# A change to a kernel

A Trainium2 kernel in raw Bass. Each change is traced through the code before it is run; then its result is given, and at the end why.

## The inputs

From the reference program:

~~~python
kernel_name = 'mk_prb_d1_jaxref_r4_11a083'
~~~

The reference program's inputs, by name, type and shape:

~~~text
L0_attn_x: float32 [16, 1024, 256]
L0_attn_Wk: float32 [256, 256]
L0_attn_bk: float32 [256]
L0_attn_Wv: float32 [256, 256]
L0_attn_bv: float32 [256]
L0_attn_Wq: float32 [256, 256]
L0_attn_bq: float32 [256]
L0_attn_Wkp: float32 [256, 256]
L0_attn_bkp: float32 [256]
L0_attn_Wqp: float32 [256, 256]
L0_attn_bqp: float32 [256]
L0_attn_phase_scale: float32 [256]
L0_attn_ln_g: float32 [256]
L0_attn_ln_b: float32 [256]
L0_attn_Wo: float32 [256, 256]
L0_attn_bo: float32 [256]
L0_ffn_Wr: float32 [8, 256]
L0_ffn_Wqkv: float32 [8, 256, 384]
L0_ffn_Wo: float32 [8, 128, 256]
~~~

## The kernel

This version passes the check below. Parts that the changes do not touch are left out, as marked.

~~~python
from contextlib import ExitStack
import numpy as np
import concourse.bass as bass
import concourse.mybir as mybir
F32 = mybir.dt.float32
F32R = mybir.dt.float32r
BF16 = mybir.dt.bfloat16
I32 = mybir.dt.int32
I16 = mybir.dt.int16
U32 = mybir.dt.uint32
ALU = mybir.AluOpType
ACT = mybir.ActivationFunctionType
AX = mybir.AxisListType
P = 128
NB, SEQ, D = 16, 1024, 256
NTOK = NB * SEQ
CH = 64
FC = D // P
HALF = 512
TPH = HALF // P
TPB = SEQ // P
UNITS = NB * (SEQ // HALF) * FC
PAIRS = UNITS - 4
HALVES = UNITS // 2
E, HP, ROT = 8, 128, 64
RH = ROT // 2
K = SEQ // 8
GROW = D + 3 * RH
QW = 3 * HP + 1
EPS = 1e-5
TWO_PI = float(2 * np.pi)
ROUND = float(1.5 * 2 ** 23)
MASKED = -1e30
SCALE = float(HP) ** -0.5
EXPERT_UNITS = NB * E
def build(nc, x, Wk, bk, Wv, bv, Wq, bq, Wkp, bkp, Wqp, bqp, phase_scale, ln_g, ln_b, Wo, bo, Wr, Wqkv, Wfo,
          rope, out):
    with ExitStack() as ctx:
        def sb(name, shape, dt=F32):
            return ctx.enter_context(nc.sbuf_tensor(name, shape, dt))
        def sem(name):
            return ctx.enter_context(nc.semaphore(name))
        xn_rows = nc.dram_tensor("xn_rows", [NTOK, GROW], F32, kind="Internal").ap()
        logit_rows = nc.dram_tensor("logit_rows", [2, NB, E, SEQ], F32, kind="Internal").ap()
# ... lines 45 to 52 left out
        w_nat = sb("w_nat", [P, 6, 2, D])
# ... lines 54 to 71 left out
        const_row = sb("const_row", [P, D])
        x_sb = sb("x_sb", [P, 2, TPB, D])
        row_area = sb("row_area", [P, max(2 * TPB * GROW, E * 2 * QW)])
        xn_sb = row_area[:, 0:2 * TPB * GROW].rearrange("p (s t w) -> p s t w", s=2, t=TPB)
        w_qkv = row_area[:, 0:E * 2 * QW].rearrange("p (e h j) -> p e h j", e=E, h=2)
        base_sb = sb("base_sb", [P, 2, TPB, D])
        xn_hi = sb("xn_hi", [P, 2, FC, HALF], F32R)
        xn_lo = sb("xn_lo", [P, 2, FC, HALF], F32R)
        bn = sb("bn", [P, 2, 2, 6])
        mv = sb("mv", [P, 2, 2, 2])
        ve = sb("ve", [P, 2, 2])
        neg_mean = sb("neg_mean", [P, 2, 2])
# ... lines 84 to 92 left out
        retr_sq = sb("retr_sq", [P, 2, FC, HALF])
        proj = sb("proj", [P, 2, TPH, D + 2])
        m_sq = sb("m_sq", [P, TPH])
        var2 = sb("var2", [P, TPH])
        var2e = sb("var2e", [P, 2, TPH])
        rstd2 = sb("rstd2", [P, 2, TPH])
        lg_sb = sb("lg_sb", [2 * E, 2, HALF])
        lg = x_sb[:, 0, 0:4, :].rearrange("p t d -> p (t d)")
        gate = x_sb[:, 0, 4:8, :].rearrange("p t d -> p (t d)")
        gate2 = x_sb[:, 1, 0:4, :].rearrange("p t d -> p (t d)")
        rank_key = x_sb[:, 1, 4:8, :].rearrange("p t d -> p (t d)")
        back_i = base_sb[:, 0, 0:4, :].rearrange("p t d -> p (t d)").bitcast(I32)
        back = base_sb[:, 0, 4:8, :].rearrange("p t d -> p (t d)")
        top8 = sb("top8", [P, 2, 8])
        picked = sb("picked", [P, K])
# ... lines 108 to 129 left out
        ps = [ctx.enter_context(nc.psum_tensor(f"bank{i}", [P, 512], F32)) for i in range(8)]
        w_in, vec_in, bo_in, wr_in, rope_in, ffn_in, wfo_in = [sem(n) for n in
            ("w_in", "vec_in", "bo_in", "wr_in", "rope_in", "ffn_in", "wfo_in")]
        pool_set, dve_set = sem("pool_set"), sem("dve_set")
        dve_passed, pool_passed = sem("dve_passed"), sem("pool_passed")
        wt_mm, wt_done, vec_mm, vec_done, fold_mm, fold_done, w_hi_done, split_done = [sem(n) for n in
            ("wt_mm", "wt_done", "vec_mm", "vec_done", "fold_mm", "fold_done",
             "w_hi_done", "split_done")]
        x_in = [[sem(f"x_in{slot}_{i}") for i in range(TPB // 2)] for slot in range(2)]
        xn_out = [sem("xn_out0"), sem("xn_out1")]
        lg_out = [sem("lg_out0"), sem("lg_out1")]
        out_out = [sem("out_out0"), sem("out_out1")]
        (bn_done, mv_done, ve_done, rstd_done, shift_done, xn_done, tp_mm, stage_done, hi_done, lo_done, lg_mm, lg_copied,
         k_mm, q_mm, v_mm,
         tanh_done, whole_done, frac_done, abs_done, trig_done, bound_done, memory_done, turned_done, retr_done,
         square_done, proj_mm, proj_done, msq_done, var_done, var2e_done, rstd2_done, final_done, base1_done,
         base_done) = [sem(n) for n in (
            "bn_done", "mv_done", "ve_done", "rstd_done", "shift_done", "xn_done", "tp_mm", "stage_done", "hi_done", "lo_done",
            "lg_mm", "lg_copied",
            "k_mm", "q_mm", "v_mm", "tanh_done", "whole_done", "frac_done", "abs_done", "trig_done", "bound_done",
            "memory_done", "turned_done", "retr_done", "square_done", "proj_mm", "proj_done", "msq_done",
            "var_done", "var2e_done", "rstd2_done", "final_done", "base1_done", "base_done")]
        lg_in, exp_done, gate_step, top_step, ids_mm, ids_done, row_base_set, wr_col_done = [sem(n) for n in (
            "lg_in", "exp_done", "gate_step", "top_step", "ids_mm", "ids_done", "row_base_set",
# ... lines 154 to 162 left out
        block = ctx.enter_context(nc.Block())
        def wait(eng, s, count):
            if not isinstance(count, int) or count > 0:
                eng.wait_ge(s, count)
        def settle(eng, passed):
            eng.sem_inc(passed, 1)
        def run_steps(eng, step):
            for s in range(-4, 8):
                step(s // 8, s % 8, s)
            with eng.Fori(1, UNITS // 8 - 1) as k:
                for m in range(8):
                    step(k, m, None)
            for s in range(UNITS - 8, UNITS + 7):
                step(s // 8, s % 8, s)
        def has(s, lo, hi):
            return s is None or lo <= s < hi
        def run_expert_steps(eng, step):
            for i in range(-3, 4):
                step(i // 4, i % 4, i)
            with eng.Fori(1, EXPERT_UNITS // 4 - 1) as k:
                for m in range(4):
                    step(k, m, None)
            for i in range(EXPERT_UNITS - 4, EXPERT_UNITS + 3):
                step(i // 4, i % 4, i)
# ... lines 187 to 190 left out
        @block.sync
        def _(sp):
            def load_x(b, slot, i):
                sp.dma_start(x_sb[:, slot, 2 * i:2 * i + 2], x_tiles[b][:, 2 * i:2 * i + 2]
                             ).then_inc(x_in[slot][i], 16)
            for i in range(TPB // 2):
                load_x(0, 0, i)
# ... lines 198 to 202 left out
            sp.dma_start(wr_nat[:, :], Wr).then_inc(wr_in, 16)
            for slot in range(2):
                sp.dma_start(xn_sb[:, slot, :, D:GROW], rope.rearrange("(t p) d -> p t d", p=P)
                             ).then_inc(rope_in, 16)
            for i in range(TPB // 2):
                load_x(1, 1, i)
            def step(k, m, s):
                b = 2 * k + m // 4
                slot = (m // 4) % 2
                if m % 4 == 1 and has(s, 0, UNITS):
                    sp.wait_ge(xn_done, 8 * b + 8)
                    if s is not None and s < 4:
                        sp.wait_ge(rope_in, 32)
                    sp.dma_start(xn_tiles[b], xn_sb[:, slot]).then_inc(xn_out[slot], 16)
                if m % 2 == 1 and has(s, 1, UNITS):
                    half = m // 2 % 2
# ... lines 219 to 226 left out
                if m % 2 == 1 and has(s, 7, UNITS + 7):
                    h_b, j = 2 * k + (m - 7) // 4, ((m - 7) // 2) % 2
                    sp.wait_ge(final_done, 4 * (4 * k + (m - 7) // 2) + 4)
                    sp.dma_start(out_tiles[h_b][:, TPH * j:TPH * j + TPH, :],
                                 base_sb[:, ((m - 7) // 4) % 2, TPH * j:TPH * j + TPH, :]).then_inc(out_out[j], 16)
            run_steps(sp, step)
            for half in range(2):
                sp.wait_ge(lg_out[half], 32 * NB)
            sp.wait_ge(base_done, UNITS)
            for part, place in enumerate((lg, gate)):
                sp.dma_start(place, logit_rows[part].rearrange("b e t -> (b e) t")).then_inc(lg_in, 16)
# ... lines 238 to 247 left out
        def _(pe):
# ... lines 249 to 286 left out
            K_BANK, Q_BANK, TP_BANK, LG_BANK = ps[0], ps[1], ps[4], ps[5]
            def step(k, m, s):
                u = 8 * k + m
                b = 2 * k + m // 4
                j, f = (m // 2) % 2, m % 2
                slot = (m // 4) % 2
                if has(s, 0, UNITS):
                    wait(pe, lo_done, u - m % 2 + 2)
# ... lines 295 to 315 left out
                if has(s, 4, UNITS + 4):
                    h, mh = 4 * k + (m - (4 if first else 5)) // 2, ((m - (4 if first else 5)) // 2) % 2
                    wait(pe, square_done, 2 * h + 2)
                    for t in range(0, 2) if first else range(2, 4):
                        bank = ps[6 + t % 2]
                        wait(pe, proj_done, 4 * h + t - 1)
                        for c in range(2):
                            pe.matmul(bank[:, 0:D + 1], retr[:, mh, c, t * P:(t + 1) * P], wo_c[:, c, :],
                                      start=(c == 0), stop=(c == 1))
                        for c in range(2):
                            mm = pe.matmul(bank[:, D + 1:D + 2], retr_sq[:, mh, c, t * P:(t + 1) * P],
                                           ones[:, 0:1], start=(c == 0), stop=(c == 1))
                        mm.then_inc(proj_mm, 1)
# ... lines 329 to 336 left out
            pe.wait_ge(top_step, 64)
            pe.wait_ge(proj_done, 4 * HALVES)
            pe.transpose(ps[0][:, 0:P], picked[:, :], ident[:, :]).then_inc(ids_mm, 1)
            pe.wait_ge(ids_done, 1)
            pe.wait_ge(wfo_in, 16)
            pe.wait_ge(ffn_in, 16 * E)
            pe.wait_ge(wr_col_done, 1)
            def expert_step(k, m, i):
                n = 4 * k + m
                if has(i, 0, EXPERT_UNITS):
# ... lines 347 to 383 left out
        @block.scalar
        def _(act):
            nc.scalar.preload_act_table_set("silu_and_others")
            for n in range(4):
# ... lines 388 to 396 left out
            for n in range(2):
                act.wait_ge(fold_mm, n + 1)
                nc.scalar.activation(w_split[:, n, :, 0, :], ps[n][:, :].rearrange("p (c d) -> p c d", c=2),
                                     ACT.Copy).then_inc(w_hi_done, 1)
            def step(k, m, s):
                u = 8 * k + m
                b = 2 * k + m // 4
                f, slot = m % 2, (m // 4) % 2
                q, mq = u - 1, (m - 1) % 8
                if has(s, -3, PAIRS + 1):
                    qslot = (mq // 4 + 1) % 2
                    if mq % 4 == 0:
                        wait(act, xn_out[qslot], 16 * (k + ((m - 1) // 4 + 1) // 2))
                        wait(act, base1_done, 4 * (2 * k + (m - 1) // 4))
                    wait(act, shift_done, q + 5)
                    for t in range(2):
                        nc.scalar.activation(xn_sb[:, qslot, 2 * (mq % 4) + t, 0:D],
                                             x_sb[:, qslot, 2 * (mq % 4) + t, :], ACT.Identity,
                                             bias=shift[:, mq % 2, t:t + 1], scale=rstd[:, mq % 2, t:t + 1]
                                             ).then_inc(xn_done, 1)
                if has(s, 0, UNITS):
                    wait(act, frac_done, u - 1)
                    for n, (bank, ready) in enumerate(((ps[0], k_mm), (ps[1], q_mm))):
                        act.wait_ge(ready, u + 1)
# ... lines 421 to 424 left out
                    wait(act, proj_mm, 4 * (4 * k + (m - 2) // 2) - 4)
                    r = ((m - 2) // 2) % 2
                    nc.scalar.activation(retr_sq[:, r, f, :], retr[:, r, f, :], ACT.Square
                                         ).then_inc(square_done, 1)
                if has(s, 1, UNITS + 1):
                    p = (m - 1) % 2
                    wait(act, frac_done, u)
                    wait(act, turned_done, u - 2)
                    nc.scalar.activation(frac_abs[:, :, :], frac[:, p], ACT.Abs).then_inc(abs_done, 1)
                    nc.scalar.activation(trig[:, p, 1], frac[:, p], ACT.Sin, scale=TWO_PI).then_inc(trig_done, 1)
                    wait(act, abs_done, u)
                    nc.scalar.activation(trig[:, p, 0], frac_abs[:, :, :], ACT.Sin, scale=-TWO_PI,
                                         bias=halfpi[:, 0:1]).then_inc(trig_done, 1)
                first = m % 2 == 0
                if has(s, 4, UNITS + 4):
                    h, mh = 4 * k + (m - (4 if first else 5)) // 2, ((m - (4 if first else 5)) // 2) % 2
                    wait(act, final_done, 4 * h - 4)
                    for t in range(0, 2) if first else range(2, 4):
                        wait(act, proj_mm, 4 * h + t + 1)
                        nc.scalar.activation(proj[:, mh, t, :], ps[6 + t % 2][:, 0:D + 2], ACT.Copy
                                             ).then_inc(proj_done, 1)
                if m % 2 == 0 and has(s, 0, UNITS):
                    wait(act, lg_mm, 4 * k + m // 2 + 1)
                    wait(act, lg_out[m // 2 % 2], 32 * b)
                    nc.scalar.activation(lg_sb[:, m // 2 % 2, :], ps[5][0:2 * E, :], ACT.Copy
                                         ).then_inc(lg_copied, 1)
                if has(s, -3, PAIRS + 1):
                    wait(act, tp_mm, q + 5)
                    wait(act, lo_done, q + 3)
                    both = ps[4][:, :].rearrange("p (c d) -> p c d", c=2)
                    nc.scalar.activation(xn_stage[:, mq % 2], both, ACT.Copy).then_inc(stage_done, 1)
                    nc.scalar.activation(xn_hi[:, mq // 2 % 2, :, mq % 2 * D:(mq % 2 + 1) * D], both, ACT.Copy
                                         ).then_inc(hi_done, 1)
            run_steps(act, step)
            nc.scalar.preload_act_table_set("exp_and_others")
            act.wait_ge(gate_step, 1)
            nc.scalar.activation(gate, lg, ACT.Exp, scale=-1.0).then_inc(exp_done, 1)
            def expert_step(k, m, i):
                n = 4 * k + m
                if has(i, 0, EXPERT_UNITS):
                    wait(act, qkv_mm, n + 1)
                    nc.scalar.activation(qkv[:, m, :], ps[1][:, 0:QW], ACT.Copy).then_inc(qkv_done, 1)
                if has(i, -1, EXPERT_UNITS - 1):
                    wait(act, xg_mm, n + 2)
                    nc.scalar.activation(xg_t[:, (m + 1) % 2], ps[0][:, 0:D].rearrange("p (c k) -> p c k", c=2),
                                         ACT.Copy).then_inc(xgt_done, 1)
                if has(i, 1, EXPERT_UNITS + 1):
                    wait(act, qkt_mm, n)
                    nc.scalar.activation(qk_t[:, (m - 1) % 2], ps[2][:, 0:2 * K].rearrange("p (t k) -> p t k", t=2),
                                         ACT.Copy).then_inc(qkt_done, 1)
                if has(i, 2, EXPERT_UNITS + 2):
                    wait(act, probt_mm, n - 1)
                    nc.scalar.activation(probs_t[:, m % 2, :], ps[4][:, 0:K], ACT.Copy).then_inc(probt_done, 1)
                if has(i, 1, EXPERT_UNITS + 1):
                    mp = (m - 1) % 4
                    wait(act, max_done, n)
                    nc.scalar.activation(probs[:, mp % 2, :], ps[3][:, 0:K], ACT.Exp, scale=SCALE,
                                         bias=neg_max[:, mp % 2:mp % 2 + 1], accum_out=row_sum[:, mp:mp + 1]
                                         ).then_inc(prob_done, 1)
                    wait(act, qkv_done, n)
                    nc.scalar.activation(gate_e[:, mp:mp + 1], qkv[:, mp, 3 * HP:QW], ACT.Exp, scale=-1.0
                                         ).then_inc(gate_done, 1)
                if has(i, 2, EXPERT_UNITS + 2):
                    wait(act, av_mm, n - 1)
                    nc.scalar.activation(av_t[:, m % 2, :], ps[5][:, 0:K], ACT.Copy).then_inc(av_done, 1)
            act.wait_ge(ids_done, 1)
            run_expert_steps(act, expert_step)
        @block.vector
        def _(dve):
            nc.vector.memset(ones[:, :], 1.0).then_inc(dve_set, 1)
            nc.vector.memset(mean_w[:, :], 1.0 / D).then_inc(dve_set, 1)
            nc.vector.memset(halfpi[:, :], float(np.pi / 2))
            nc.vector.memset(power[:, :], -0.5)
            nc.vector.memset(restart[:, :], 1.0).then_inc(bn_done, 1)
            nc.vector.memset(wo_c[:, :, D:D + 1], 1.0)
            dve.wait_ge(bn_done, 1)
            nc.vector.memset(restart[:, :].rearrange("p (n c) -> p n c", c=CH)[:, :, 0:1], 0.0
                             ).then_inc(bn_done, 1)
            dve.wait_ge(vec_done, 1)
            dve.wait_ge(wt_done, 4)
            dve.wait_ge(dve_set, 2)
            for c in range(2):
                nc.vector.tensor_scalar(wo_g[:, c, :], w_tr[:, 3, c, :], vec[:, 6, c:c + 1], None, ALU.mult
                                        ).then_inc(dve_set, 1)
            nc.vector.tensor_scalar(turns[:, :], vec[:, 5, :], 1.0 / TWO_PI, None, ALU.mult)
            for c in range(2):
                nc.vector.tensor_scalar(lnb_cols[:, c, :], ones[:, :], vec[:, 7, c:c + 1], None, ALU.mult
                                        ).then_inc(dve_set, 1)
            def as_f32(ap):
                return ap.bitcast(F32)
            dve.wait_ge(vec_done, 2)
            nc.vector.tensor_copy(w_split[:, 2, :, 0, :], w_tr[:, 2]).then_inc(split_done, 1)
            nc.vector.tensor_copy(wr_split[:, :, 0, :], wr_t[:, :, :]).then_inc(split_done, 1)
            dve.wait_ge(split_done, 2)
            nc.vector.tensor_tensor(w_split[:, 2, :, 1, :], w_tr[:, 2], as_f32(w_split[:, 2, :, 0, :]), ALU.subtract
                                    ).then_inc(split_done, 1)
            nc.vector.tensor_tensor(wr_split[:, :, 1, :], wr_t[:, :, :], as_f32(wr_split[:, :, 0, :]), ALU.subtract
                                    ).then_inc(split_done, 1)
            for n in range(2):
                dve.wait_ge(w_hi_done, n + 1)
                nc.vector.tensor_tensor(w_split[:, n, :, 1, :], ps[n][:, :].rearrange("p (c d) -> p c d", c=2),
                                        as_f32(w_split[:, n, :, 0, :]), ALU.subtract).then_inc(split_done, 1)
            dve.wait_ge(fold_mm, 3)
            nc.vector.tensor_tensor(kq_bias[:, :, :], ps[2][:, 0:4].rearrange("p (n c) -> p n c", n=2),
                                    vec[:, 2:4, :], ALU.add).then_inc(fold_done, 1)
            dve.wait_ge(fold_mm, 4)
            nc.vector.tensor_tensor(wo_c[:, :, 0:D], wo_g[:, :, :],
                                    ps[3][:, 0:D].unsqueeze(1).to_broadcast([P, 2, D]), ALU.subtract
                                    ).then_inc(fold_done, 1)
            dve.wait_ge(fold_mm, 5)
            nc.vector.tensor_copy(const_row[:, :], ps[6][:, 0:D]).then_inc(fold_done, 1)
            dve.wait_ge(fold_done, 3)
            BN0 = 2
            def step(k, m, s):
                u = 8 * k + m
                f = m % 2
                has_pair, has_unit, had_unit = has(s, -4, PAIRS), has(s, 0, UNITS), has(s, 1, UNITS + 1)
                has_stats = m % 2 == 0 and has(s, 6, UNITS + 5)
                has_final = m % 2 == 1 and has(s, 7, UNITS + 6)
                slot = (m // 4 + 1) % 2
                both = tanhs[:, m % 2].rearrange("p n t -> p (n t)")
                if has_unit:
                    wait(dve, tanh_done, 2 * u + 2)
                    nc.vector.tensor_scalar(whole[:, :], both, turns[:, f:f + 1], ROUND, ALU.mult, ALU.add
                                            ).then_inc(whole_done, 1)
                if has_pair:
                    wait(dve, x_in[slot][m % 4], 16 * (k + (m // 4 + 1) // 2) + 16)
                    nc.vector.bn_stats(bn[:, m % 2, 0, :], x_sb[:, slot, 2 * (m % 4), :]).then_inc(bn_done, 1)
                if has_unit:
                    wait(dve, trig_done, 2 * u - 2)
                    dve.wait_ge(whole_done, u + 1)
                    nc.vector.scalar_tensor_tensor(
                        out=frac[:, m % 2].rearrange("p n t -> p (n t)"), in0=both, scalar=turns[:, f:f + 1],
                        in1=whole[:, :].bitcast(I16).rearrange("p (t w) -> p t w", w=2)[:, :, 0],
                        op0=ALU.mult, op1=ALU.subtract).then_inc(frac_done, 1)
                if has_pair:
                    nc.vector.bn_stats(bn[:, m % 2, 1, :], x_sb[:, slot, 2 * (m % 4) + 1, :]).then_inc(bn_done, 1)
                p, mr = (m - 1) % 2, ((m - 1) // 2) % 2
                if had_unit:
                    wait(dve, v_mm, u)
                    wait(dve, trig_done, 2 * u)
                    nc.vector.scalar_tensor_tensor(
                        out=bound[:, :, :], in0=ps[2 + p][:, :].unsqueeze(1).to_broadcast([P, 2, HALF]),
                        scalar=vec[:, 4, p:p + 1], in1=trig[:, p, :, 0, :], op0=ALU.add, op1=ALU.mult
                    ).then_inc(bound_done, 1)
                if has_pair:
                    wait(dve, shift_done, u + 3)
                    dve.wait_ge(bn_done, BN0 + 2 * u + 10)
                    settle(dve, dve_passed)
                    for t in range(2):
                        nc.vector.bn_aggr(mv[:, m % 2, t, :], bn[:, m % 2, t, :]).then_inc(mv_done, 1)
                if had_unit:
                    wait(dve, bound_done, u)
                    nc.vector.tensor_tensor_scan(memory[:, :, :].rearrange("p n t -> p (n t)"), restart[:, :],
                                                 bound[:, :, :].rearrange("p n t -> p (n t)"), 0.0,
                                                 ALU.mult, ALU.add).then_inc(memory_done, 1)
                if has_stats:
                    h, mh = 4 * k + (m - 6) // 2, ((m - 6) // 2) % 2
                    total, total_sq = proj[:, mh, :, D], proj[:, mh, :, D + 1]
                    wait(dve, proj_done, 4 * h + 4)
                    nc.vector.scalar_tensor_tensor(out=m_sq[:, :], in0=total, scalar=1.0 / (D * D), in1=total,
                                                   op0=ALU.mult, op1=ALU.mult).then_inc(msq_done, 1)
                def final(tiles):
                    h, mh = 4 * k + (m - 7) // 2, ((m - 7) // 2) % 2
                    for t in tiles:
                        row = base_sb[:, ((m - 7) // 4) % 2, TPH * mh + t, :]
                        nc.vector.scalar_tensor_tensor(out=row, in0=proj[:, mh, t, 0:D],
                                                       scalar=rstd2[:, mh, t:t + 1], in1=row,
                                                       op0=ALU.mult, op1=ALU.add).then_inc(final_done, 1)
                if has_final:
                    wait(dve, base_done, 8 * k + m - 5)
                    wait(dve, rstd2_done, 4 * k + (m - 7) // 2 + 1)
                    final([0])
                if had_unit:
                    wait(dve, retr_done, u - 1)
                    wait(dve, memory_done, u)
                    nc.vector.tensor_tensor(turned[:, :, :], memory[:, :, :], trig[:, p, :, 1, :], ALU.mult
                                            ).then_inc(turned_done, 1)
                if has_stats:
                    wait(dve, msq_done, h + 1)
                    nc.vector.scalar_tensor_tensor(out=var2[:, :], in0=total_sq, scalar=1.0 / D, in1=m_sq[:, :],
                                                   op0=ALU.mult, op1=ALU.subtract).then_inc(var_done, 1)
                if has_final:
                    final([1])
                if has_stats:
                    wait(dve, rstd2_done, h - 1)
                    wait(dve, var_done, h + 1)
                    nc.vector.tensor_scalar(var2e[:, mh, :], var2[:, :], 0.0, EPS * D, ALU.max, ALU.add
                                            ).then_inc(var2e_done, 1)
                if has_final:
                    final([2, 3])
            run_steps(dve, step)
            dve.wait_ge(lg_in, 32)
            nc.vector.tensor_tensor(lg, lg, gate, ALU.add).then_inc(gate_step, 1)
            dve.wait_ge(exp_done, 1)
            nc.vector.tensor_scalar(gate, gate, 1.0, None, ALU.add).then_inc(gate_step, 1)
            dve.wait_ge(gate_step, 2)
            nc.vector.reciprocal(gate2, gate).then_inc(gate_step, 1)
            dve.wait_ge(gate_step, 3)
            steps = 0
            def top_rounds(values, replaced_by, keep):
                nonlocal steps
                for r in range(K // 8):
                    eight = picked[:, 8 * r:8 * r + 8] if keep else top8[:, r % 2, :]
                    nc.vector.max(eight, values).then_inc(top_step, 1)
                    steps += 1
                    dve.wait_ge(top_step, steps)
                    nc.vector.match_replace(values, eight, values, replaced_by).then_inc(top_step, 1)
                    steps += 1
                    dve.wait_ge(top_step, steps)
            top_rounds(gate2, -1.0, False)
            dve.wait_ge(row_base_set, 2)
            nc.vector.tensor_copy(back, back_i).then_inc(gate_step, 1)
            dve.wait_ge(gate_step, 4)
            nc.vector.scalar_tensor_tensor(out=rank_key, in0=gate2, scalar=0.0, in1=back, op0=ALU.is_lt,
                                           op1=ALU.mult).then_inc(gate_step, 1)
            dve.wait_ge(gate_step, 5)
            top_rounds(rank_key, 0.0, True)
            for j in range(2):
                dve.wait_ge(xn_out[j], 16 * NB // 2)
            nc.vector.tensor_copy(w_qkv[:, :, :, 3 * HP:QW].rearrange("p e c o -> p e (c o)"),
                                  wr_t[:, :, :].rearrange("p c e -> p e c")).then_inc(wr_col_done, 1)
            dve.wait_ge(ids_mm, 1)
            by_expert = "p (e b) -> p e b"
            nc.vector.tensor_tensor(row_ids[:, :].rearrange(by_expert, e=E),
                                    row_base[:, :].rearrange(by_expert, e=E),
                                    ps[0][:, 0:P].rearrange("p (b e) -> p e b", e=E), ALU.subtract
                                    ).then_inc(ids_done, 1)
            def expert_step(k, m, i):
                n = 4 * k + m
                if has(i, 0, EXPERT_UNITS):
                    heads = qkv[:, m, 0:2 * HP]
                    rotated = heads.rearrange("p (t h r) -> p t h r", t=2, r=RH)[:, :, 0:2, :]
                    row = xg[:, m, :]
                    cos = row[:, D:D + RH].unsqueeze(1).unsqueeze(1).to_broadcast([P, 2, 2, RH])
                    wait(dve, qkv_done, n + 1)
                    nc.vector.tensor_tensor(turn_a[:, m % 2], rotated, cos, ALU.mult).then_inc(turn_done, 1)
                    for h in range(2):
                        sin = row[:, D + (1 + h) * RH:D + (2 + h) * RH].unsqueeze(1).to_broadcast([P, 2, RH])
                        nc.vector.tensor_tensor(turn_b[:, m % 2, :, h, :], rotated[:, :, 1 - h, :], sin, ALU.mult
                                                ).then_inc(turn_done, 1)
                    dve.wait_ge(turn_done, 3 * n + 3)
                    nc.vector.tensor_tensor(
                        heads.rearrange("p (t j) -> p t j", t=2)[:, :, 0:ROT], turn_a[:, m % 2].rearrange("p t h r -> p t (h r)"),
                        turn_b[:, m % 2].rearrange("p t h r -> p t (h r)"), ALU.add).then_inc(rope_done, 1)
                if has(i, 1, EXPERT_UNITS + 1):
                    u = (m - 1) % 2
                    wait(dve, score_mm, n)
                    nc.vector.tensor_scalar(scratch_s[:, :], ps[3][:, 0:K], -SCALE, None, ALU.mult, ALU.min,
                                            accum_out=neg_max[:, u:u + 1]).then_inc(max_done, 1)
                if has(i, 3, EXPERT_UNITS + 3):
                    u = (m - 3) % 4
                    wait(dve, gate_done, n - 2)
                    nc.vector.scalar_tensor_tensor(out=denom[:, :], in0=gate_e[:, u:u + 1], scalar=1.0,
                                                   in1=row_sum[:, u:u + 1], op0=ALU.add, op1=ALU.mult
                                                   ).then_inc(denom_done, 1)
                    wait(dve, denom_done, n - 2)
                    nc.vector.reciprocal(row_scale[:, u % 2:u % 2 + 1], denom[:, :]).then_inc(scale_done, 1)
                    wait(dve, scattered[u], 16 * (k + (m - 3) // 4))
                    wait(dve, xp_mm, n - 2)
                    wait(dve, scale_done, n - 2)
                    nc.vector.tensor_scalar(xp[:, u, :], ps[6 + u % 2][:, 0:D], row_scale[:, u % 2:u % 2 + 1], None,
                                            ALU.mult).then_inc(xp_done, 1)
            run_expert_steps(dve, expert_step)
        @block.gpsimd
        def _(pool):
            nc.gpsimd.memset(ident[:, :], 0.0).then_inc(pool_set, 1)
            nc.gpsimd.memset(causal[:, :], 0.0).then_inc(pool_set, 1)
            pool.wait_ge(pool_set, 2)
            nc.gpsimd.affine_select(out=ident[:, :], in_=ident[:, :], compare_op=ALU.not_equal, fill=1.0, base=0,
                                    pattern=[[-1, P]], channel_multiplier=1).then_inc(pool_set, 1)
            nc.gpsimd.affine_select(out=causal[:, :], in_=causal[:, :], compare_op=ALU.is_ge, fill=MASKED, base=0,
                                    pattern=[[-1, K]], channel_multiplier=1).then_inc(pool_set, 1)
            pool.wait_ge(pool_set, 4)
            nc.gpsimd.tensor_copy(ident_bf[:, :], ident[:, :]).then_inc(pool_set, 1)
            nc.gpsimd.iota(row_base[:, :], pattern=[[0, E], [SEQ, NB]], base=SEQ, channel_multiplier=0
                           ).then_inc(row_base_set, 1)
            pool.wait_ge(bn_done, 2)
            pool.wait_ge(fold_done, 3)
            def step(k, m, s):
                u = 8 * k + m
                if has(s, -2, PAIRS + 2):
                    mq = (m - 2) % 8
                    wait(pool, hi_done, u + 3)
                    place = (slice(None), mq // 2 % 2, slice(None), slice(mq % 2 * D, (mq % 2 + 1) * D))
                    nc.gpsimd.tensor_tensor(xn_lo[place], xn_stage[:, mq % 2], xn_hi[place].bitcast(F32),
                                            ALU.subtract).then_inc(lo_done, 1)
                if has(s, 1, UNITS + 1):
                    b, slot, i = 2 * k + (m - 1) // 4, ((m - 1) // 4) % 2, (m - 1) % 4
                    if i == 0:
                        wait(pool, xn_done, 8 * b + 8)
                    if i % 2 == 0:
                        wait(pool, out_out[i // 2], 16 * (b - 1))
                    tiles = base_sb[:, slot, 2 * i:2 * i + 2]
                    nc.gpsimd.tensor_tensor(tiles, x_sb[:, slot, 2 * i:2 * i + 2],
                                            xn_sb[:, slot, 2 * i:2 * i + 2, 0:D], ALU.add).then_inc(base1_done, 1)
                    wait(pool, base1_done, u)
                    nc.gpsimd.tensor_tensor(tiles, tiles, const_row[:, :].unsqueeze(1).to_broadcast([P, 2, D]),
                                            ALU.add).then_inc(base_done, 1)
                if has(s, -4, PAIRS):
                    wait(pool, mv_done, 2 * u + 10)
                    wait(pool, xn_done, 2 * u + 6)
                    settle(pool, pool_passed)
                    nc.gpsimd.tensor_scalar(ve[:, m % 2, :], mv[:, m % 2, :, 1], EPS, None, ALU.add).then_inc(ve_done, 1)
                    nc.gpsimd.tensor_scalar(neg_mean[:, m % 2, :], mv[:, m % 2, :, 0], -1.0, None, ALU.mult
                                            ).then_inc(ve_done, 1)
                    pool.wait_ge(ve_done, 2 * u + 10)
                    nc.gpsimd.tensor_tensor(rstd[:, m % 2, :], ve[:, m % 2, :], power[:, 0:2], ALU.pow
                                            ).then_inc(rstd_done, 1)
                    pool.wait_ge(rstd_done, u + 5)
                    nc.gpsimd.tensor_tensor(shift[:, m % 2, :], neg_mean[:, m % 2, :], rstd[:, m % 2, :], ALU.mult
                                            ).then_inc(shift_done, 1)
                if has(s, 1, UNITS + 1):
                    wait(pool, turned_done, u)
                    wait(pool, proj_mm, 4 * (4 * k + (m - 1) // 2) - 4)
                    nc.gpsimd.tensor_tensor(retr[:, (m - 1) // 2 % 2, (m - 1) % 2, :], turned[:, 0, :],
                                            turned[:, 1, :], ALU.add).then_inc(retr_done, 1)
                if m % 2 == 0 and has(s, 6, UNITS + 5):
                    h, mh = 4 * k + (m - 6) // 2, ((m - 6) // 2) % 2
                    wait(pool, var2e_done, h + 1)
                    wait(pool, final_done, 4 * h - 4)
                    nc.gpsimd.tensor_tensor(rstd2[:, mh, :], var2e[:, mh, :], power[:, 0:TPH], ALU.pow
                                            ).then_inc(rstd2_done, 1)
            run_steps(pool, step)
            for j in range(2):
# ... lines 750 to 752 left out
            pool.wait_ge(ids_done, 1)
            def expert_step(k, m, i):
                n = 4 * k + m
                if has(i, -3, EXPERT_UNITS - 3):
# ... lines 757 to 763 left out
                    pool.wait_ge(ids_in_set, n + 4)
                    settle(pool, pool_passed)
                    nc.gpsimd.indirect_dma_start(
                        out=xg[:, g, :], out_offset=None, in_=xn_rows,
                        in_offset=bass.IndirectOffsetOnAxis(ap=ids_in[:, g:g + 1].bitcast(U32), axis=0)
                    ).then_inc(gathered[g], 16)
                if has(i, 3, EXPERT_UNITS + 3):
# ... lines 771 to 776 left out
                    wait(pool, xp_done, n - 2)
                    settle(pool, pool_passed)
                    nc.gpsimd.indirect_dma_start(
                        out=out_rows, out_offset=bass.IndirectOffsetOnAxis(ap=ids_out[:, g:g + 1].bitcast(U32),
                                                                           axis=0),
                        in_=xp[:, g, :], in_offset=None, compute_op=ALU.add).then_inc(scattered[g], 16)
            run_expert_steps(pool, expert_step)
            for g in range(4):
                pool.wait_ge(scattered[g], 16 * EXPERT_UNITS // 4)
def rope_rows():
    inv_freq = (1.0 / np.float32(10000.0) ** (np.arange(RH, dtype=np.float32) * np.float32(2.0) / np.float32(ROT))
                ).astype(np.float32)
    angle = np.arange(SEQ, dtype=np.float32)[:, None] * inv_freq
    cos, sin = np.cos(angle), np.sin(angle)
    return np.ascontiguousarray(np.concatenate([cos, -sin, sin], axis=1).astype(np.float32))
_INS = ["L0_attn_x", "L0_attn_Wk", "L0_attn_bk", "L0_attn_Wv", "L0_attn_bv", "L0_attn_Wq", "L0_attn_bq",
        "L0_attn_Wkp", "L0_attn_bkp", "L0_attn_Wqp", "L0_attn_bqp", "L0_attn_phase_scale", "L0_attn_ln_g",
        "L0_attn_ln_b", "L0_attn_Wo", "L0_attn_bo", "L0_ffn_Wr", "L0_ffn_Wqkv", "L0_ffn_Wo"]
def kernel(**inputs):
# ... lines 796 to 799 left out
    for name in _INS:
        a = np.ascontiguousarray(inputs[name])
        arrays[f"in_{name}"] = a
        args.append(nc.dram_tensor(f"in_{name}", a.shape, mybir.dt.from_np(a.dtype), kind="ExternalInput").ap())
    arrays["rope_rows"] = rope_rows()
    args.append(nc.dram_tensor("rope_rows", [SEQ, 3 * RH], F32, kind="ExternalInput").ap())
    args.append(nc.dram_tensor("out_x", [NB, SEQ, D], F32, kind="ExternalOutput").ap())
# ... lines 807 to 810 left out
~~~

## The check

Each version is built for the chip and then run in the instruction-level simulator with its race detector on. The run must end, and the outputs must be finite and agree with the reference within bounds. A version can fail by a data race, a semaphore race, a deadlock, NaN or inf, wrong values, a read of memory that it has not written, or a refusal by the build. The simulator fills memory that was never written with NaN and refuses most reads of bytes that still belong to an earlier tile.

## Change 1, to the kernel above

~~~diff
--- before.py
+++ after.py
@@ -542,14 +542,30 @@
                 has_stats = m % 2 == 0 and has(s, 6, UNITS + 5)
                 has_final = m % 2 == 1 and has(s, 7, UNITS + 6)
                 slot = (m // 4 + 1) % 2
+                p = (m - 1) % 2
                 both = tanhs[:, m % 2].rearrange("p n t -> p (n t)")
+                def final(t):
+                    h, mh = 4 * k + (m - 7) // 2, ((m - 7) // 2) % 2
+                    row = base_sb[:, ((m - 7) // 4) % 2, TPH * mh + t, :]
+                    nc.vector.scalar_tensor_tensor(out=row, in0=proj[:, mh, t, 0:D],
+                                                   scalar=rstd2[:, mh, t:t + 1], in1=row,
+                                                   op0=ALU.mult, op1=ALU.add).then_inc(final_done, 1)
+                if has_pair:
+                    wait(dve, x_in[slot][m % 4], 16 * (k + (m // 4 + 1) // 2) + 16)
+                    for t in range(2):
+                        nc.vector.bn_stats(bn[:, m % 2, t, :], x_sb[:, slot, 2 * (m % 4) + t, :]).then_inc(bn_done, 1)
                 if has_unit:
+                    if s == 1:
+                        wait(dve, frac_done, 1)
                     wait(dve, tanh_done, 2 * u + 2)
                     nc.vector.tensor_scalar(whole[:, :], both, turns[:, f:f + 1], ROUND, ALU.mult, ALU.add
                                             ).then_inc(whole_done, 1)
                 if has_pair:
-                    wait(dve, x_in[slot][m % 4], 16 * (k + (m // 4 + 1) // 2) + 16)
-                    nc.vector.bn_stats(bn[:, m % 2, 0, :], x_sb[:, slot, 2 * (m % 4), :]).then_inc(bn_done, 1)
+                    wait(dve, shift_done, u + 3)
+                    dve.wait_ge(bn_done, BN0 + 2 * u + 10)
+                    settle(dve, dve_passed)
+                    for t in range(2):
+                        nc.vector.bn_aggr(mv[:, m % 2, t, :], bn[:, m % 2, t, :]).then_inc(mv_done, 1)
                 if has_unit:
                     wait(dve, trig_done, 2 * u - 2)
                     dve.wait_ge(whole_done, u + 1)
@@ -557,9 +573,17 @@
                         out=frac[:, m % 2].rearrange("p n t -> p (n t)"), in0=both, scalar=turns[:, f:f + 1],
                         in1=whole[:, :].bitcast(I16).rearrange("p (t w) -> p t w", w=2)[:, :, 0],
                         op0=ALU.mult, op1=ALU.subtract).then_inc(frac_done, 1)
-                if has_pair:
-                    nc.vector.bn_stats(bn[:, m % 2, 1, :], x_sb[:, slot, 2 * (m % 4) + 1, :]).then_inc(bn_done, 1)
-                p, mr = (m - 1) % 2, ((m - 1) // 2) % 2
+                if has_final:
+                    wait(dve, base_done, 8 * k + m - 5)
+                    wait(dve, rstd2_done, 4 * k + (m - 7) // 2 + 1)
+                    final(0)
+                    final(1)
+                if has_stats:
+                    h, mh = 4 * k + (m - 6) // 2, ((m - 6) // 2) % 2
+                    total, total_sq = proj[:, mh, :, D], proj[:, mh, :, D + 1]
+                    wait(dve, proj_done, 4 * h + 4)
+                    nc.vector.scalar_tensor_tensor(out=m_sq[:, :], in0=total, scalar=1.0 / (D * D), in1=total,
+                                                   op0=ALU.mult, op1=ALU.mult).then_inc(msq_done, 1)
                 if had_unit:
                     wait(dve, v_mm, u)
                     wait(dve, trig_done, 2 * u)
@@ -567,52 +591,29 @@
                         out=bound[:, :, :], in0=ps[2 + p][:, :].unsqueeze(1).to_broadcast([P, 2, HALF]),
                         scalar=vec[:, 4, p:p + 1], in1=trig[:, p, :, 0, :], op0=ALU.add, op1=ALU.mult
                     ).then_inc(bound_done, 1)
-                if has_pair:
-                    wait(dve, shift_done, u + 3)
-                    dve.wait_ge(bn_done, BN0 + 2 * u + 10)
-                    settle(dve, dve_passed)
-                    for t in range(2):
-                        nc.vector.bn_aggr(mv[:, m % 2, t, :], bn[:, m % 2, t, :]).then_inc(mv_done, 1)
+                if has_stats:
+                    wait(dve, msq_done, h + 1)
+                    nc.vector.scalar_tensor_tensor(out=var2[:, :], in0=total_sq, scalar=1.0 / D, in1=m_sq[:, :],
+                                                   op0=ALU.mult, op1=ALU.subtract).then_inc(var_done, 1)
+                if has_final:
+                    final(2)
                 if had_unit:
                     wait(dve, bound_done, u)
                     nc.vector.tensor_tensor_scan(memory[:, :, :].rearrange("p n t -> p (n t)"), restart[:, :],
                                                  bound[:, :, :].rearrange("p n t -> p (n t)"), 0.0,
                                                  ALU.mult, ALU.add).then_inc(memory_done, 1)
                 if has_stats:
-                    h, mh = 4 * k + (m - 6) // 2, ((m - 6) // 2) % 2
-                    total, total_sq = proj[:, mh, :, D], proj[:, mh, :, D + 1]
-                    wait(dve, proj_done, 4 * h + 4)
-                    nc.vector.scalar_tensor_tensor(out=m_sq[:, :], in0=total, scalar=1.0 / (D * D), in1=total,
-                                                   op0=ALU.mult, op1=ALU.mult).then_inc(msq_done, 1)
-                def final(tiles):
-                    h, mh = 4 * k + (m - 7) // 2, ((m - 7) // 2) % 2
-                    for t in tiles:
-                        row = base_sb[:, ((m - 7) // 4) % 2, TPH * mh + t, :]
-                        nc.vector.scalar_tensor_tensor(out=row, in0=proj[:, mh, t, 0:D],
-                                                       scalar=rstd2[:, mh, t:t + 1], in1=row,
-                                                       op0=ALU.mult, op1=ALU.add).then_inc(final_done, 1)
+                    wait(dve, rstd2_done, h - 1)
+                    wait(dve, var_done, h + 1)
+                    nc.vector.tensor_scalar(var2e[:, mh, :], var2[:, :], 0.0, EPS * D, ALU.max, ALU.add
+                                            ).then_inc(var2e_done, 1)
                 if has_final:
-                    wait(dve, base_done, 8 * k + m - 5)
-                    wait(dve, rstd2_done, 4 * k + (m - 7) // 2 + 1)
-                    final([0])
+                    final(3)
                 if had_unit:
                     wait(dve, retr_done, u - 1)
                     wait(dve, memory_done, u)
                     nc.vector.tensor_tensor(turned[:, :, :], memory[:, :, :], trig[:, p, :, 1, :], ALU.mult
                                             ).then_inc(turned_done, 1)
-                if has_stats:
-                    wait(dve, msq_done, h + 1)
-                    nc.vector.scalar_tensor_tensor(out=var2[:, :], in0=total_sq, scalar=1.0 / D, in1=m_sq[:, :],
-                                                   op0=ALU.mult, op1=ALU.subtract).then_inc(var_done, 1)
-                if has_final:
-                    final([1])
-                if has_stats:
-                    wait(dve, rstd2_done, h - 1)
-                    wait(dve, var_done, h + 1)
-                    nc.vector.tensor_scalar(var2e[:, mh, :], var2[:, :], 0.0, EPS * D, ALU.max, ALU.add
-                                            ).then_inc(var2e_done, 1)
-                if has_final:
-                    final([2, 3])
             run_steps(dve, step)
             dve.wait_ge(lg_in, 32)
             nc.vector.tensor_tensor(lg, lg, gate, ALU.add).then_inc(gate_step, 1)
~~~

### Trace

1. The hunks in order.
 - Hunk 1: `p` moves to the top of the step and `mr` is dropped. `final` becomes `final(t)`, touching `proj`, `rstd2`, `base_sb`, `final_done`. Both `bn_stats` move to the front with the `x_in` wait (`bn`, `bn_done`). A new `if s == 1: wait(dve, frac_done, 1)` precedes `whole`. `bn_aggr` moves up behind `whole` with its two waits and `settle` (`mv`, `mv_done`).
 - Hunk 2: `final(0)`, `final(1)` and the `m_sq` block move between `frac` and `bound`.
 - Hunk 3: `var2` and `final(2)` go between `bound` and the scan; `var2e` and `final(3)` go between the scan and `turned`; the old places are removed.
 No shape, bank or buffer size changes.

2. Names. `h, mh, total, total_sq` are set in the first `has_stats` block, before the `var2` and `var2e` uses under the same condition. `final` computes its own `h, mh`. `p` is set before `bound`. `mr` has no remaining use in the vector step. All operands and opcodes are the old ones, starting at partition 0, so the quadrant rule on two SBUF inputs does not apply.

3. `whole` is one buffer: does `whole` of unit u overwrite what `frac` of unit u-1 still reads? The Trainium skill's TensorE page gives VectorE a strict FIFO queue, but its VectorE page warns that the automatic DRAIN after each op does not make a same-engine read-after-write safe, so a wait is looked for here too. For u=5: step 4 issues `frac`, then `bound`, then `wait(dve, bound_done, 4)`, the `bound` that stands behind `frac` in the queue. That wait is passed before step 5 begins. For u=1: step 0 has no `had_unit`, no stats and no final; its `dve.wait_ge(bn_done, 12)` now stands before `frac`, so nothing later covers that read. The new `wait(dve, frac_done, 1)` at s=1 covers exactly this trip. For u=2, step 1 has `had_unit` and waits `bound_done` 1. Inside the `Fori`, s is None and `had_unit` is always true. The read-after-write remains under `dve.wait_ge(whole_done, u + 1)`.

4. `bn` and `mv`. The count: two memsets on `bn_done`, then two per pair from s=-4; after step u the total is 2+2(u+5)=2u+12, which is `BN0 + 2 * u + 10`. So `bn_aggr` sees both halves. `bn[:, m % 2]` is rewritten at step u after `bn_aggr` of step u-2; step u-1 waited for its own `bn_stats`, queued behind that `bn_aggr`. `mv` is reused under `wait(dve, shift_done, u + 3)`: pool's count after step s is s+5, so this means pool step u-2, whose `shift` follows the reads of `mv` in `ve` and `neg_mean`. At s=-4 the count is -1 and no wait is needed. `x_sb` reads still follow the `x_in` wait. The reload line is left out; the printed `base1_done` chain runs through `xn_done`, `shift_done` and `mv_done`, so consumption of the tile is still implied by it.

5. `bound`, `memory`, `turned`. Scan u waits `bound_done` u. `bound` u comes after `turned` u-1, which had waited `memory_done` u-1, so scan u-1 has finished reading `bound`. Scan u overwrites `memory`, which `turned` u-1 reads; `bound` u was queued behind that `turned` and its completion is waited. `turned` keeps `retr_done` u-1 and `memory_done` u. `ps[2 + p]` is still read under `v_mm`; PE's line releasing that bank is left out, and `bound_done` counts are unchanged.

6. Statistics. `m_sq` waits `proj_done` 4h+4; `var2` waits `msq_done` h+1; `var2e` waits `rstd2_done` h-1 and `var_done` h+1. Rewriting `m_sq` two steps later follows the `var_done` wait of the earlier `var2`. Rewriting `var2` against the earlier `var2e` read: for h=1 at step 8, step 7 waited `rstd2_done` 1, and pool produced that after `var2e_done` 1. The same holds at steps 130 and 132 through step 131's final, where no `had_unit` remains.

7. Finals. At step 7, h=0: `base_done` 2 covers units 0 and 1, tiles 0 to 3; `rstd2_done` 1 covers all four columns. The four calls run in order 0,1,2,3 with four increments. ACT reuses `proj` for h after `final_done` 4h-4, meaning finals through h-2, each issued behind that half's statistics reads. Output waits 4h+4. The last final is at s=133: k=16, m=5, h=64-1=63, `rstd2_done` 64, `base_done` 128, both reached.

8. Does an earlier wait close a cycle? Step 7's final now blocks `bound`, on pool step 6. Pool step 6 needs `hi_done` 9 (ACT step 5), `mv_done` 22 (DVE step 6), `xn_done` 18 (ACT step 5), `turned_done` 6 (DVE step 6, its last instruction), `proj_mm` 4 (PE step 5), and `var2e_done` 1 (DVE step 6). None needs DVE step 7. Pool's `out_out` at step 9 needs 16, the h=0 output after DVE step 7; at step 11 it needs h=1, DVE step 9. Both lie behind the final that would wait on pool.

9. Even step 8: `m_sq` waits `proj_done` 8, which ACT reaches in step 7. But `whole` in step 8 already waits `tanh_done` 18, from ACT step 8, so the earlier place adds no dependency. ACT step 7 needs `frac_done` 7 (DVE step 6), `turned_done` 5, and for h=1 `final_done` 0. PE step 7 needs `square_done` 4 (ACT step 5), `proj_done` up to 6 (ACT step 6) and `lo_done` 8 (pool step 5). In the tail, step 130 has no `tanh` wait; its `proj_done` 252 comes from ACT step 129, which waits finals through h=60 (DVE step 127). Some PE and SP lines are left out; nothing printed asks for the current DVE step's `bound` there.

10. ACT's reuse of `tanhs`, `trig` and `frac`. `tanhs` u waits `frac_done` u-1, covering `whole` and `frac` u-2, in that queue order still. `frac` u waits `trig_done` 2u-2. `trig` waits `turned_done` u-2, and `turned` still comes after `bound`. The relative order that these counts depend on is intact.

11. Weighing: no fault was found. The riskiest place is the rewrite of `whole` at step 1, where the moved `bn_done` wait no longer covers the read; `wait(dve, frac_done, 1)` closes it. The residual risk is in the left-out PE and SP waits. The forecast is that the check passes.

Verdict before the run: it passes the check (chance of passing: 90 in 100).

### Result

The version passed the check.

## Why change 1 passed

A near version failed with a data race:

~~~text
RaceCondition: Single-core race (core 0)
WRITE(w_nat) without proper synchronization with prior op READ(w_nat) which is DVE instruction #43, but this WRITE is only synchronized with DVE instructions through #42.
Prior Instruction I-2895 : DVE TensorScalarPtr wait:S[whole_done]>=1 out=[dt.float32@frac_set:[[2048, 128], [1, 1024]]] in=[dt.float32@tanhs_set:[[2048, 128], [1, 1024]], dt.float32@turns_set:[[2, 128], [1, 1]], dt.int16@w_nat_set:[[6144, 128], [2, 1024]]] op0=AluOpType.mult reverse0=False op1=AluOpType.subtract reverse1=False apply_transpose=False is_tensor_scalar_addr=False is_scalar_tensor_tensor=True is_tensor_tensor_scan=False negate_second_output=False  update:S[frac_done]++1
[cut]
~~~

From that version to this one:

~~~diff
--- before.py
+++ after.py
@@ -556,4 +556,6 @@
                         nc.vector.bn_stats(bn[:, m % 2, t, :], x_sb[:, slot, 2 * (m % 4) + t, :]).then_inc(bn_done, 1)
                 if has_unit:
+                    if s == 1:
+                        wait(dve, frac_done, 1)
                     wait(dve, tanh_done, 2 * u + 2)
                     nc.vector.tensor_scalar(whole[:, :], both, turns[:, f:f + 1], ROUND, ALU.mult, ALU.add
~~~

The change could most easily have broken at the second write of `whole`, which the message shows lying in `w_nat`. `whole` is a single buffer: `frac` of unit 0 reads it and `whole` of unit 1 overwrites it.

In the kernel before the change, the second `bn_stats` stood behind `frac`. Step 0's `dve.wait_ge(bn_done, BN0 + 2 * u + 10)`, a wait for 12, therefore came after that read. Change 1 puts both `bn_stats` and this wait before `frac`. In step 0 `had_unit` is false, and in step 1 its block comes after `whole`, so no `bound_done` wait stood between that read and the overwrite either.

The near version differs only by lacking `if s == 1:` and `wait(dve, frac_done, 1)`. Its message names as prior op the `frac` instruction (`update:S[frac_done]++1`, `wait:S[whole_done]>=1`), DVE #43, with ordering only through #42. The writer is not named; likely it is `whole` of unit 1. #42 is likely the second `bn_aggr`, reached through `mv_done` 10, pool's `shift_done` 5 and ACT.

From u=2 on, the previous step's `wait(dve, bound_done, u)` covers the read, because `bound` is queued behind `frac`.

The deciding rule comes from the message: queue position on DVE does not by itself order a write after an earlier read; a wait or an explicit drain must cover it.

The trace in hindsight. The forecast was right. The tail numbers in steps 6, 7 and 9 are false: `UNITS` is 16 * 2 * 2 = 64, and the trace counted as if it were 128. In step 6 the tail steps are 66, 68 and 67, not 130, 132 and 131. In step 7 the last final is at s=69 with k=8, m=5 and h=31, and it waits `rstd2_done` 32 and `base_done` 64. In step 9 the tail step is 66; its `proj_done` 124 comes from ACT step 65, which waits finals through h=28 (DVE step 63). The arguments hold with these numbers. Step 3 decided it: it found that step 0's `dve.wait_ge(bn_done, 12)` now stands before `frac` and that the new line covers "exactly this trip", which the near version's run confirms. The other recounted values hold, among them 2u+12 on `bn_done`, `mv_done` 22 and `xn_done` 18.

Steps 4, 5 and 9 touched left-out lines (the `x_sb` reload, PE's release of the `ps[2 + p]` bank, some PE and SP waits). In the simulator the pass settles those doubts and step 8's question about a cycle; it settles nothing about the chip.

To carry over. When a reordering on one engine moves a wait ahead of a read of a single-buffered scratch, look for a later wait that covers that read before the next overwrite, and test the first trips separately, where conditional blocks that normally supply it are absent.
